# A change to a kernel

A Trainium2 kernel in Tile for eight cores. Each change is traced through the code before it is run; then its result is given, and at the end why.

## The inputs

From the reference program:

~~~python
kernel_name = 'mk_decoder_preln_d1_seqx_r8_404d3a'
~~~

The reference program's inputs, by name, type and shape, before any split over the cores:

~~~text
x: bfloat16 [4, 256, 256]
ctx_2048: bfloat16 [4, 256, 256]
L0_attn_w_qkv: bfloat16 [768, 256]
L0_attn_w_o: bfloat16 [256, 256]
L0_ffn_w1: bfloat16 [1024, 256]
L0_ffn_b1: bfloat16 [1024]
L0_ffn_w2: bfloat16 [256, 1024]
L0_ffn_b2: bfloat16 [256]
~~~

## The kernel

This version passes the check below. Lines that stand in the diff are not repeated here, as marked.

~~~python
import numpy as np
import ml_dtypes
from concourse import mybir
import concourse.bass as bass
from concourse.libnrt import PhysicalAddress, get_dma_mask_from_physical, logical_to_physical_core_id
A = mybir.AluOpType
F = mybir.ActivationFunctionType
X = mybir.AxisListType.X
f32 = mybir.dt.float32
bf = mybir.dt.bfloat16
i32 = mybir.dt.int32
ET = mybir.EngineType
MAGIC = 12582912.0
NEG = -1.0e9
SC32 = float(1.0 / np.sqrt(np.float32(32.0)))
RLO, RHI = 1.0e-20, 1.0e25
SAFE_BITS = int(np.float32(128 * 24).view(np.int32))
def input_shard_spec():
    return {
        "x": (("core_a", "core_b"), None, None),
        "ctx_2048": (("core_a", "core_b"), None, None),
    }
def kernel(tc, ins, outs):
    nc = tc.nc
    V, S, T, G, SP = nc.vector, nc.scalar, nc.tensor, nc.gpsimd, nc.sync
    x, ctx = ins["x"], ins["ctx_2048"]
# ... lines 27 to 45 stand in the diff
        tc.tile_pool(name="pb", bufs=1, space=bass.MemoryType.PSUM) as pb,
        tc.tile_pool(name="pt", bufs=2, space=bass.MemoryType.PSUM) as pt,
    ):
        def bank(tag, name):
            return pb.tile([128, 512], f32, tag=tag, name=name)
        def tbank(tag, name):
            return pb.tile([128, 8, 128], bf, tag=tag, name=name)
        cpv = lambda d, s: V.tensor_copy(d, s)
        cps = lambda d, s: S.activation(d, s, F.Copy)
        sgn = lambda d, s: S.activation(d, s, F.Sign)
# ... lines 56 to 74 stand in the diff
            hid = SP.partition_id() % 2
            cst = cp.tile([128, 256], bf, name="cst")
            SP.dma_start(out=cst[:], in_=cn_d[bass.ds(hid, 1), :, :].rearrange("o p k -> (o p) k"))
            xo = cp.tile([128, 256], bf, name="xo")
            cx = cp.tile([128, 256], bf, name="cx")
            for t, s in ((xo, x), (cx, ctx)):
                src = s[0, :, :].rearrange("(j h r) d -> h j r d", h=2, r=32)[bass.ds(hid, 1)]
                SP.dma_start(out=t[:], in_=src.rearrange("o j r d -> (o j) r d"))
            wot = cp.tile([128, 2, 256], bf, name="wot")
            SP.dma_start(out=wot[:], in_=wo[:, :].rearrange("(t p) d -> p t d", p=128))
            w1t = cp.tile([128, 8, 256], bf, name="w1t")
# ... lines 86 to 98 stand in the diff
            V.memset(oneb[:], 1.0)
            Vs = cp.tile([128, 2, 16, 17], bf, name="Vs")
# ... lines 101 to 196 stand in the diff
                for t in range(2):
                    T.transpose(pwo[:, 2 * dt + t, :], wot[:, t, 128 * dt:128 * dt + 128], ident)
            for nb in range(2):
                T.transpose(pwo[:, 4 + nb, :], cx[:, 128 * nb:128 * nb + 128], ident)
            cpv(woT[:].rearrange("p a b c -> p (a b c)"), pwo[:, 0:4, :].rearrange("p a b -> p (a b)"))
            cpv(cxT[:, :, :, 0:32], pwo[:, 4:6, :].rearrange("p n (g c) -> p n g c", g=4))
            w1T = cp.tile([128, 2, 8, 128], bf, name="w1T")
            w2T = cp.tile([128, 8, 2, 128], bf, name="w2T")
            def w1half(dt):
                p = pt.tile([128, 8, 128], bf, tag="pt", name="pw1")
                for t in range(8):
                    T.transpose(p[:, t, :], w1t[:, t, 128 * dt:128 * dt + 128], ident)
                return lambda: sgn(w1T[:, dt, :, :], p[:])
            def w2half(hh):
                p = pt.tile([128, 8, 128], bf, tag="pt", name="pw2")
                for o in range(4):
                    for t in range(2):
                        T.transpose(p[:, 2 * o + t, :], w2t[:, t, 128 * (4 * hh + o):128 * (4 * hh + o) + 128], ident)
                return lambda: sgn(w2T[:, 4 * hh:4 * hh + 4, :, :].rearrange("p a b c -> p (a b) c"), p[:])
            wab = cp.tile([128, 2, 2048], bf, name="wab")
            wsum = cp.tile([128, 2], f32, name="wsum")
            wmean = cp.tile([128, 2], f32, name="wmean")
            junk = cp.tile([128, 512], bf, name="junk")
            def absw(i, src):
                V.tensor_scalar(wab[:, i, :].bitcast(i32), src.bitcast(i32), 0x7FFF7FFF, None, A.bitwise_and)
            def sumw(i, p, k):
                T.matmul(p[:], oneM[:], wab[:, i, 512 * k:512 * k + 512], start=k == 0, stop=k == 3)
            def sumw2(i, p):
                S.activation(junk[:], p[:], F.Copy, accum_out=wsum[:, i:i + 1])
            absw(0, w1t[:].rearrange("p a b -> p (a b)"))
            absw(1, w2t[:].rearrange("p a b -> p (a b)"))
# ... lines 228 to 253 stand in the diff
            rc = cp.tile([128, 24], f32, name="rc")
            V.reciprocal(rc[:, 0:16], av[:, :, 16])
            cxa = cp.tile([128, 256], bf, name="cxa")
# ... lines 257 to 303 stand in the diff
                    for nb in range(2):
# ... lines 305 to 401 stand in the diff
                V.tensor_scalar(r127[:], r[:], 127.0, None, A.mult)
# ... lines 403 to 442 stand in the diff
                sc = bank("s%d" % p, "sc")
                T.matmul(sc[:, 0:256], QTz[r0:r0 + 32, et, par, :], KT[r0:r0 + 32, et, :], start=True, stop=True)
                sm = wp.tile([128, 256], f32, tag="sm", name="sm")
                V.scalar_tensor_tensor(sm[:], sc[:, 0:256], 0.25, maskb[:], A.mult, A.add)
                nm = wp.tile([128, 1], f32, tag="nm", name="nm")
                V.tensor_reduce(nm[:], sm[:], X, A.max, negate=True)
                e = wp.tile([128, 256], bf, tag="e", name="e")
                su = wp.tile([128, 1], f32, tag="su", name="su")
                S.activation(e[:], sm[:], F.Exp, bias=nm[:], accum_out=su[:])
                rc1 = wp.tile([128, 1], f32, tag="rc", name="rc1")
                V.reciprocal(rc1[:], su[:])
                eT = wp.tile([128, 2, 128], bf, tag="eT", name="eT")
                pe = pt.tile([128, 8, 128], bf, tag="pt", name="pe")
                for kt in range(2):
                    T.transpose(pe[:, kt, :], e[:, 128 * kt:128 * kt + 128], ident)
                cpv(eT[:], pe[:, 0:2, :])
                o = bank("mm", "o")
                for kt in range(2):
                    T.matmul(o[:, 0:16], eT[:, kt, :], Vs[:, kt, h, 0:16], start=kt == 0, stop=kt == 1)
# ... lines 462 to 478 stand in the diff
                    V.tensor_scalar(nms[:], nm[:], SC32, None, A.mult)
                    e = wp.tile([128, 256], bf, tag="e", name="e")
                    su = wp.tile([128, 1], f32, tag="su", name="su")
                    S.activation(e[:], sc[:, 0:256], F.Exp, bias=nms[:], scale=SC32, accum_out=su[:])
                    rc1 = wp.tile([128, 1], f32, tag="rc", name="rc1")
                    V.reciprocal(rc1[:], su[:])
                    eT = wp.tile([128, 2, 128], bf, tag="eT", name="eT")
                    pe = pt.tile([128, 8, 128], bf, tag="pt", name="pe")
                    for nb in range(2):
                        T.transpose(pe[:, nb, :], e[:, 128 * nb:128 * nb + 128], ident)
                    cpv(eT[:], pe[:, 0:2, :])
                    o = bank("mm", "o")
# ... lines 491 to 498 stand in the diff
                rank = arm.logical % 8
                if rank == 0:
                    total = 0
                    for r in range(1, 8):
                        src = logical_to_physical_core_id(arm.logical + r, arm.node_id_4, trn_type="TRN2")
                        total += bin(get_dma_mask_from_physical(src, int(arm) % 128)).count("1")
                    cc.wait_entry_barrier(synchronizes=[gd[:, :, :]])
                    cc.wait_inc(recv, total, acquire=[gd[:, :, :]])
                    SP.dma_start(out=out[0, :, :].rearrange("(j h r) d -> h j r d", h=2, r=32)[0], in_=mine[:])
                    SP.dma_start(out=out[1:4, :, :].rearrange("b (p s) d -> (b p) (s d)", s=8),
                                 in_=gd[1:4, :, :].rearrange("b (p s) d -> (b p) (s d)", s=8))
                    SP.dma_start(out=out[0, :, :].rearrange("(j h r) d -> h j r d", h=2, r=32)[1],
                                 in_=gd[0, :, :].rearrange("(j h r) d -> h j r d", h=2, r=32)[1])
                else:
                    dst = logical_to_physical_core_id(arm.logical - rank, arm.node_id_4, trn_type="TRN2")
                    pa0 = PhysicalAddress.from_phys(dst, node_id=arm.node_id_4)
                    mask = get_dma_mask_from_physical(int(arm) % 128, dst)
                    cc.remote_dma(gd[rank // 2, :, :].rearrange("(j h r) d -> h j r d", h=2, r=32)[rank % 2], mine[:], remote_sem=recv,
                                  pid=pa0.pnc, routing_id=pa0.rid, dma_engine_mask=mask)
~~~

## The check

Each version is built for the chip and then run in the instruction-level simulator with its race detector on. The run must end, and the outputs must be finite and agree with the reference within bounds. A version can fail by a data race, a semaphore race, a deadlock, NaN or inf, wrong values, a read of memory that it has not written, or a refusal by the build. The simulator fills memory that was never written with NaN and refuses most reads of bytes that still belong to an earlier tile. Tile gives a tile its slot at its first write; tiles of one tag take their slots in the order in which the code first writes them, while other ready work may be reordered; a deadlock over slots is found when the kernel is built.

## Change 1, to the kernel above

~~~diff
--- before.py
+++ after.py
@@ -27,19 +27,23 @@
     wqkv, wo = ins["L0_attn_w_qkv"], ins["L0_attn_w_o"]
     w1, b1, w2, b2 = ins["L0_ffn_w1"], ins["L0_ffn_b1"], ins["L0_ffn_w2"], ins["L0_ffn_b2"]
     out = outs[0]
-    id_np = np.zeros((128, 160), np.float32)
-    id_np[:, 0:128] = np.eye(128)
-    id_np[np.arange(128), 128 + np.arange(128) % 32] = 1.0
-    id_d = nc.inline_tensor(id_np.astype(ml_dtypes.bfloat16), name="id_d")
-    cn = np.zeros((2, 128, 256), np.float32)
     mb_np = np.zeros((2, 128, 256), np.float32)
     for h in range(2):
         for p in range(128):
             mb_np[h, p, 64 * (p // 32) + 32 * h + p % 32 + 1:] = NEG
-            for s in range(2):
-                cn[h, p, 128 * s + 64 * s + 32 * h + p % 32 + 1:128 * s + 128] = NEG
-    cn_d = nc.inline_tensor(cn.astype(ml_dtypes.bfloat16), name="cn_d")
+    cn_np = mb_np.copy()
+    cn_np[:, 0:64, 128:256] = 0.0
+    cn_d = nc.inline_tensor(cn_np.astype(ml_dtypes.bfloat16), name="cn_d")
     mask_d = nc.inline_tensor(mb_np, name="mask_d")
+    ce_np = np.zeros((128, 2, 259), np.float32)
+    for mb in range(2):
+        ce_np[:, mb, 2:258] = -1.0 / 256
+        ce_np[np.arange(128), mb, 2 + 128 * mb + np.arange(128)] += 1.0
+    ce_np[:, :, 258] = 1.0 / 256
+    ce_d = nc.inline_tensor(ce_np.astype(ml_dtypes.bfloat16), name="ce_d")
+    ef = np.array([np.sqrt(256e-11 / (1.0 + 1e-6)), 1e-5 * 16 * np.sqrt(1e-11)])
+    ef_hi = ef.astype(ml_dtypes.bfloat16).astype(np.float64)
+    ef_lo = (ef - ef_hi).astype(ml_dtypes.bfloat16).astype(np.float64)
     with (
         tc.tile_pool(name="c", bufs=1) as cp,
         tc.tile_pool(name="w", bufs=2) as wp,
@@ -56,19 +60,22 @@
         gd = nc.dram_tensor("gd", (4, 256, 256), bf)
         mine = cp.tile([128, 256], bf, name="mine")
         with tc.manual_schedule():
+            nhalf = cp.tile([128, 2], f32, name="nhalf")
+            V.memset(nhalf[:], -0.5)
             warm = cp.tile([128, 512], bf, name="warm")
             V.memset(warm[:], 0.0)
-            nhalf = cp.tile([128, 2], f32, name="nhalf")
-            V.memset(nhalf[:], -0.5)
+            epsb = cp.tile([128, 1], f32, name="epsb")
+            V.memset(epsb[:], 1e-5)
             dum = cp.tile([128, 1], f32, name="dum")
+            ident_t = cp.tile([128, 128], bf, name="ident_t")
+            ident = ident_t[:]
+            G.memset(ident, 0.0)
+            G.affine_select(out=ident, in_=ident, compare_op=A.not_equal, fill=1.0, base=0, pattern=[[-1, 128]], channel_multiplier=1)
             xa = cp.tile([128, 2, 256], bf, name="xa")
             SP.dma_start(out=xa[:], in_=x[0, :, :].rearrange("(t p) d -> p t d", p=128))
             wq = cp.tile([128, 6, 256], bf, name="wq")
             S.dma_start(out=wq[:, 0:4, :], in_=wqkv[0:512, :].rearrange("(t p) d -> p t d", p=128))
-            idt = cp.tile([128, 160], bf, name="idt")
-            SP.dma_start(out=idt[:], in_=id_d[:, :])
             S.dma_start(out=wq[:, 4:6, :], in_=wqkv[512:768, :].rearrange("(t p) d -> p t d", p=128))
-            ident = idt[:, 0:128]
             S.add_instruction(mybir.InstLoadActFuncSet(act_func_set_id=6, name=nc.get_next_instruction_name(), engine=ET.Activation))
             S.activation(dum[:], nhalf[:, 0:1], F.Exp)
             hv = V.partition_id() % 2
@@ -86,13 +93,11 @@
             SP.dma_start(out=w1t[:], in_=w1[:, :].rearrange("(t p) d -> p t d", p=128))
             w2t = cp.tile([128, 2, 1024], bf, name="w2t")
             SP.dma_start(out=w2t[:], in_=w2[:, :].rearrange("(t p) d -> p t d", p=128))
+            cen_t = cp.tile([128, 2, 259], bf, name="cen_t")
+            SP.dma_start(out=cen_t[:], in_=ce_d[:, :, :])
             b1r = cp.tile([128, 1024], bf, name="b1r")
-            G.memset(b1r[:], 0.0)
-            SP.dma_start(out=b1r[0:2, :], in_=b1[:].unsqueeze(0).broadcast_to((2, 1024)))
             b2b = cp.tile([128, 256], bf, name="b2b")
-            SP.dma_start(out=b2b[:], in_=b2[:].unsqueeze(0).broadcast_to((128, 256)))
             maskb = cp.tile([128, 256], f32, name="maskb")
-            SP.dma_start(out=maskb[:], in_=mask_d[bass.ds(hid, 1), :, :].rearrange("o p k -> (o p) k"))
             wqTz = cp.tile([128, 2, 2, 2, 128], bf, name="wqTz")
             V.memset(wqTz[:], 0.0)
             oneb = cp.tile([128, 1], bf, name="oneb")
@@ -101,96 +106,113 @@
             V.memset(Vs[:, :, :, 16:17], 1.0)
             cxT = cp.tile([128, 2, 4, 33], bf, name="cxT")
             V.memset(cxT[:, :, :, 32:33], 1.0)
-            E2 = cp.tile([128, 4, 2, 2, 128], bf, name="E2")
-            V.memset(E2[:, :, :, :, 0:64], 0.0)
-            xcp = cp.tile([128, 258], f32, name="xcp")
-            xc = xcp[:, 1:257]
-            V.memset(xcp[:, 0:1], float(np.sqrt(256e-11 / (1.0 + 1e-6))))
-            V.memset(xcp[:, 257:258], float(1e-5 * 16 * np.sqrt(1e-11)))
-            hh = cp.tile([128, 1025], f32, name="hh")
-            V.memset(hh[:, 1024:1025], float(np.sqrt(1024e-6)))
-            ams = cp.tile([128, 5], f32, name="ams")
-            V.memset(ams[:, 4:5], float(1e-5 * 32 * 1e-3))
+            z = cp.tile([128, 259], bf, name="z")
+            zlo = cp.tile([128, 259], bf, name="zlo")
+            for i in range(2):
+                V.memset(z[:, i:i + 1], float(ef_hi[i]))
+                V.memset(zlo[:, i:i + 1], float(ef_lo[i]))
+            hh = cp.tile([128, 1029], f32, name="hh")
+            V.memset(hh[:, 0:1], float(np.sqrt(1024e-6)))
+            V.memset(hh[:, 1028:1029], float(1e-5 * 32 * 1e-3))
+            E2 = cp.tile([128, 16, 128], bf, name="E2")
+            G.memset(E2[:, :, 0:64], 0.0)
+            oneM = cp.tile([128, 128], bf, name="oneM")
+            G.memset(oneM[:], 1.0)
             hl = cp.tile([128, 128], bf, name="hl")
-            V.memset(hl[:], 0.0)
-            oneM = cp.tile([128, 128], bf, name="oneM")
-            V.memset(oneM[:], 1.0)
+            G.memset(hl[:], 0.0)
+            G.memset(b1r[:], 0.0)
+            SP.dma_start(out=b1r[0:2, :], in_=b1[:].unsqueeze(0).broadcast_to((2, 1024)))
+            SP.dma_start(out=b2b[:], in_=b2[:].unsqueeze(0).broadcast_to((128, 256)))
+            SP.dma_start(out=maskb[:], in_=mask_d[bass.ds(hid, 1), :, :].rearrange("o p k -> (o p) k"))
             def dummy(n, d):
                 for i in range(n):
                     T.matmul(d[:], warm[:, 0:128], warm[:], start=True, stop=True)
-            dummy(7, bank("s3", "dm"))
+            dummy(6, bank("s0", "dm"))
             st1 = cp.tile([128, 2, 6], f32, name="st1")
             mv1 = cp.tile([128, 2, 2], f32, name="mv1")
             rr = cp.tile([128, 2], f32, name="rr1")
-            def rsq(dst, var, eps):
+            def rstd(dst, var):
+                lv = wp.tile([128, 2], f32, tag="lv", name="lv")
                 n = dst.shape[1]
-                ve = wp.tile([128, 2], f32, tag="ve", name="ve")
-                V.tensor_scalar(ve[:, 0:n], var, eps, None, A.add)
-                G.tensor_tensor(dst, ve[:, 0:n], nhalf[:, 0:n], A.pow)
+                S.activation(lv[:, 0:n], var, F.Ln, bias=epsb[:])
+                S.activation(dst, lv[:, 0:n], F.Exp, scale=-0.5)
             V.bn_stats(st1[:, 0, :], xa[:, 0, :])
             V.bn_stats(st1[:, 1, :], xa[:, 1, :])
             V.bn_aggr(mv1[:, 0, :], st1[:, 0, :])
             V.bn_aggr(mv1[:, 1, :], st1[:, 1, :])
-            rsq(rr[:], mv1[:, :, 1], 1e-5)
+            xm = cp.tile([128, 2, 256], bf, name="xm")
+            for t in range(2):
+                V.tensor_scalar(xm[:, t, :], xa[:, t, :], mv1[:, t, 0:1], None, A.subtract)
+            rstd(rr[:], mv1[:, :, 1])
             wqT = cp.tile([128, 2, 4, 128], bf, name="wqT")
-            pqw = tbank("s0", "pqw")
-            pkw = pt.tile([128, 8, 128], bf, tag="pt", name="pkw")
-            pvw = pt.tile([128, 8, 128], bf, tag="pt", name="pvw")
-            for pw_, e0 in ((pqw, 0), (pkw, 2), (pvw, 4)):
+            def wtr(p, e0):
                 for i in range(2):
                     for dt in range(2):
-                        T.transpose(pw_[:, 2 * dt + i, :], wq[:, e0 + i, 128 * dt:128 * dt + 128], ident)
-                if e0 == 0:
-                    p4 = pqw[:, 0:4, :].rearrange("p (d e) (a b c) -> p d (e a) b c", d=2, b=2, c=16)
-                    for par in range(2):
-                        cps(wqTz[:, :, par, :, :].rearrange("p d e (a b c) -> p d (e a) b c", b=2, c=16)[:, :, :, par, :],
-                            p4[:, :, :, par, :])
-                else:
-                    cps(wqT[:, :, e0 - 2:e0, :], pw_[:, 0:4, :].rearrange("p (d e) c -> p d e c", d=2))
+                        T.transpose(p[:, 2 * dt + i, :], wq[:, e0 + i, 128 * dt:128 * dt + 128], ident)
+            pqw = tbank("po", "pqw")
+            pkw = pt.tile([128, 8, 128], bf, tag="pt", name="pkw")
+            pvw = tbank("s3", "pvw")
+            pxn = tbank("mm", "pxn")
+            wtr(pqw, 0)
+            p4 = pqw[:, 0:4, :].rearrange("p (d e) (a b c) -> p d (e a) b c", d=2, b=2, c=16)
+            for par in range(2):
+                cps(wqTz[:, :, par, :, :].rearrange("p d e (a b c) -> p d (e a) b c", b=2, c=16)[:, :, :, par, :],
+                    p4[:, :, :, par, :])
+            wtr(pkw, 2)
+            cps(wqT[:, :, 0:2, :], pkw[:, 0:4, :].rearrange("p (d e) c -> p d e c", d=2))
             xn = cp.tile([128, 2, 256], bf, name="xn")
             for t in range(2):
-                V.tensor_scalar(xn[:, t, :], xa[:, t, :], mv1[:, t, 0:1], rr[:, t:t + 1], A.subtract, A.mult)
-            pxn = tbank("mm", "pxn")
+                V.tensor_scalar(xn[:, t, :], xm[:, t, :], rr[:, t:t + 1], None, A.mult)
             for t in range(2):
                 for dt in range(2):
                     T.transpose(pxn[:, 2 * dt + t, :], xn[:, t, 128 * dt:128 * dt + 128], ident)
+            wtr(pvw, 4)
+            cps(wqT[:, :, 2:4, :], pvw[:, 0:4, :].rearrange("p (d e) c -> p d e c", d=2))
             xnT = cp.tile([128, 2, 256], bf, name="xnT")
             xnTo = cp.tile([128, 2, 128], bf, name="xnTo")
             V.tensor_copy(xnT[:].rearrange("p a b -> p (a b)"), pxn[:, 0:4, :].rearrange("p a b -> p (a b)"))
             V.tensor_copy(xnTo[:].rearrange("p a (o j r) -> p (a j) o r", o=1, r=32),
                           pxn[:, 0:4, :].rearrange("p a (j t r) -> p (a j) t r", t=2, r=32)[:, :, bass.ds(hv, 1), :])
-            i32b = idt[:, 128:160].unsqueeze(1).broadcast_to((128, 4, 32))
+            def mask1(u):
+                sc = bank("s%d" % u, "sc1")
+                T.matmul(sc[:], cst[:, 0:128], ident.unsqueeze(1).broadcast_to((128, 4, 128)), start=True, stop=False)
+                return sc
+            sc1 = [mask1(u) for u in range(3)]
             KT = cp.tile([128, 2, 256], bf, name="KT")
             QTz = cp.tile([128, 2, 2, 128], bf, name="QTz")
-            pk = pt.tile([128, 512], f32, tag="pt", name="pk")
-            for et in range(2):
+            E1 = cp.tile([128, 16, 128], bf, name="E1")
+            def kmm(et, pk):
                 for dt in range(2):
-                    T.matmul(pk[:, 256 * et:256 * et + 256], wqT[:, dt, et, :], xnT[:, dt, :], start=dt == 0, stop=dt == 1)
-            cps(KT[:].rearrange("p a b -> p (a b)"), pk[:])
-            for et in range(2):
-                pq = pt.tile([128, 512], f32, tag="pt", name="pq0") if et == 0 else bank("mm", "pq1")
+                    T.matmul(pk[:, 0:256], wqT[:, dt, et, :], xnT[:, dt, :], start=dt == 0, stop=dt == 1)
+                cps(KT[:, et, :], pk[:, 0:256])
+            def qmm(et, pq):
                 for par in range(2):
                     c0 = 128 * par
                     for dt in range(2):
                         T.matmul(pq[:, c0:c0 + 128], wqTz[:, dt, par, et, :], xnTo[:, dt, :], start=dt == 0, stop=dt == 1)
-                (cps if et else cpv)(QTz[:, et, :, :].rearrange("p a b -> p (a b)"), pq[:, 0:256])
-            pv = bank("po", "pv")
+                cpv(QTz[:, et, :, :].rearrange("p a b -> p (a b)"), pq[:, 0:256])
+            def score1(u):
+                et = u // 2
+                for pp in range(2):
+                    r0 = 32 * (2 * (u % 2) + pp)
+                    T.matmul(sc1[u][:, 256 * pp:256 * pp + 256], KT[r0:r0 + 32, et, 0:128],
+                             QTz[r0:r0 + 32, et, :, :].rearrange("p a b -> p (a b)"), start=False, stop=pp == 1)
+                S.activation(E1[:, 4 * u:4 * u + 4, :].rearrange("p a c -> p (a c)"), sc1[u][:], F.Exp, scale=0.25)
+            kmm(0, pt.tile([128, 512], f32, tag="pt", name="pk0"))
+            qmm(0, pt.tile([128, 512], f32, tag="pt", name="pq0"))
+            kmm(1, bank("po", "pk1"))
+            qmm(1, bank("mm", "pq1"))
+            sc1.append(mask1(3))
+            score1(0)
+            score1(1)
+            pv = pt.tile([128, 512], f32, tag="pt", name="pv")
             for kt in range(2):
                 for dt in range(2):
                     T.matmul(pv[:, 256 * kt:256 * kt + 256], xnT[:, dt, 128 * kt:128 * kt + 128],
                              wqT[:, dt, 2:4, :].rearrange("p a b -> p (a b)"), start=dt == 0, stop=dt == 1)
             V.tensor_copy(Vs[:, :, :, 0:16], pv[:].rearrange("p (k h d) -> p k h d", k=2, h=16))
-            E1 = cp.tile([128, 4, 2, 2, 128], bf, name="E1")
-            for p in range(4):
-                r0 = 32 * p
-                sc = bank("s%d" % p, "sc1")
-                for et in range(2):
-                    T.matmul(sc[:, 256 * et:256 * et + 256], KT[r0:r0 + 32, et, 0:128],
-                             QTz[r0:r0 + 32, et, :, :].rearrange("p a b -> p (a b)"), start=et == 0, stop=False)
-                for s in range(2):
-                    T.matmul(sc[:].rearrange("p (h j r) -> p h j r", h=4, r=32)[:, :, s, :],
-                             cst[r0:r0 + 32, 128 * s:128 * s + 128], i32b[r0:r0 + 32], start=False, stop=s == 1)
-                S.activation(E1[:, p, :, :, :].rearrange("p a b c -> p (a b c)"), sc[:], F.Exp, scale=0.25)
+            score1(2)
+            score1(3)
             woT = cp.tile([128, 2, 2, 128], bf, name="woT")
             pwo = pt.tile([128, 8, 128], bf, tag="pt", name="pwo")
             for dt in range(2):
@@ -228,26 +250,21 @@
             pav = bank("mm", "pav")
             av = pav[:, 0:272].rearrange("p (h d) -> p h d", d=17)
             po = bank("po", "po")
-            for p in range(4):
-                r0 = 32 * p
-                sc = bank("s%d" % p, "sc2")
-                for et in range(2):
-                    T.matmul(sc[:, 128 * et:128 * et + 128], KT[r0:r0 + 32, et, 128:256],
-                             QTz[r0:r0 + 32, et, :, 64:128], start=et == 0, stop=False)
-                for s in range(2):
-                    T.matmul(sc[:, 0:256].rearrange("p (h j r) -> p h j r", h=4, r=32)[:, :, s, :],
-                             cst[r0:r0 + 32, 128 * s:128 * s + 128], i32b[r0:r0 + 32], start=False, stop=s == 1)
-                S.activation(E2[:, p, :, :, 64:128].rearrange("p a b c -> p (a b) c"),
-                             sc[:, 0:256].rearrange("p (a c) -> p a c", c=64), F.Exp, scale=0.25)
-                if p == 0:
+            for u in range(4):
+                sc = bank("s%d" % u, "sc2")
+                T.matmul(sc[:, 0:256], cst[:, 128:256], ident[:, 64:128].unsqueeze(1).broadcast_to((128, 4, 64)), start=True, stop=False)
+                et = u // 2
+                for pp in range(2):
+                    r0 = 32 * (2 * (u % 2) + pp)
+                    T.matmul(sc[:, 128 * pp:128 * pp + 128], KT[r0:r0 + 32, et, 128:256],
+                             QTz[r0:r0 + 32, et, :, 64:128], start=False, stop=pp == 1)
+                S.activation(E2[:, 4 * u:4 * u + 4, 64:128], sc[:, 0:256].rearrange("p (a c) -> p a c", c=64), F.Exp, scale=0.25)
+                if u == 0:
                     sg1a = w1half(0)
             T.matmul(po[:, 0:256], ident, xo[:], start=True, stop=False)
-            for p in range(4):
-                for et in range(2):
-                    for par in range(2):
-                        h = et * 8 + p * 2 + par
-                        T.matmul(av[:, h, :], E1[:, p, et, par, :], Vs[:, 0, h, :], start=True, stop=False)
-                        T.matmul(av[:, h, :], E2[:, p, et, par, :], Vs[:, 1, h, :], start=False, stop=True)
+            for h in range(16):
+                T.matmul(av[:, h, :], E1[:, h, :], Vs[:, 0, h, :], start=True, stop=False)
+                T.matmul(av[:, h, :], E2[:, h, :], Vs[:, 1, h, :], start=False, stop=True)
             sg1b = w1half(1)
             sg1a()
             sg1b()
@@ -257,47 +274,58 @@
             V.tensor_tensor(cxa[:].rearrange("p (h d) -> p h d", d=16), av[:, :, 0:16],
                             rc[:, 0:16].unsqueeze(2).broadcast_to((128, 16, 16)), A.mult)
             cxaT = cp.tile([128, 2, 128], bf, name="cxaT")
-            def oproj(po, stop):
-                for dt in range(2):
-                    T.matmul(po[:, 0:256], cxaT[:, dt, :], woT[:, dt, :, :].rearrange("p a b -> p (a b)"), start=False,
-                             stop=stop and dt == 1)
-            def cxat():
+            def oproj(po):
                 p = tbank("s0", "pcx")
                 for dt in range(2):
                     T.transpose(p[:, dt, :], cxa[:, 128 * dt:128 * dt + 128], ident)
                 cpv(cxaT[:].rearrange("p a b -> p (a b)"), p[:, 0:2, :].rearrange("p a b -> p (a b)"))
-            z = cp.tile([128, 256], bf, name="z")
+                for dt in range(2):
+                    T.matmul(po[:, 0:256], cxaT[:, dt, :], woT[:, dt, :, :].rearrange("p a b -> p (a b)"), start=False,
+                             stop=dt == 1)
             cxr = cp.tile([128, 256], bf, name="cxr")
             mvz = cp.tile([128, 2], f32, name="mvz")
-            def ln2(po):
+            def ln2(po, first):
                 st = wp.tile([128, 6], f32, tag="st", name="st")
                 r = wp.tile([128, 1], f32, tag="r", name="r")
                 V.bn_stats(st[:], po[:, 0:256])
                 V.bn_aggr(mvz[:], st[:])
-                rsq(r[:], mvz[:, 1:2], 1e-5)
-                V.tensor_scalar(z[:], po[:, 0:256], mvz[:, 0:1], None, A.subtract)
+                if first:
+                    rstd(r[:], mvz[:, 1:2])
+                else:
+                    ve = wp.tile([128, 1], f32, tag="ve", name="ve")
+                    V.tensor_scalar(ve[:], mvz[:, 1:2], 1e-5, None, A.add)
+                    G.tensor_tensor(r[:], ve[:], nhalf[:, 0:1], A.pow)
+                V.tensor_scalar(z[:, 2:258], po[:, 0:256], mvz[:, 0:1], None, A.subtract)
                 V.tensor_scalar(cxr[:], cx[:], r[:], None, A.mult)
-            cxat()
-            oproj(po, True)
+                V.scalar_tensor_tensor(zlo[:, 2:258], po[:, 0:256], mvz[:, 0:1], z[:, 2:258], A.subtract, A.subtract)
+                V.tensor_copy(z[:, 258:259], mvz[:, 0:1])
+                V.tensor_tensor(zlo[:, 258:259], mvz[:, 0:1], z[:, 258:259], A.subtract)
+            oproj(po)
             sg2a = w2half(0)
             sg2b = w2half(1)
-            sg2a()
-            ln2(po)
+            dummy(2, bank("s0", "dm"))
+            ln2(po, True)
             EX = cp.tile([128, 4, 2, 256], bf, name="EX")
             prx = bank("mm", "prx")
             rx = prx[:, 0:264].rearrange("p (m g c) -> p m g c", m=2, g=4)
+            xr = cp.tile([128, 2, 4, 32], bf, name="xr")
             scx = []
             for g in (1, 2, 3, 0):
                 r0 = 32 * g
                 sc = bank("s%d" % g, "scx")
                 for nb in range(2):
-                    T.matmul(sc[:, 256 * nb:256 * nb + 256], cxr[r0:r0 + 32, 128 * nb:128 * nb + 128], z[r0:r0 + 32, :],
+                    T.matmul(sc[:, 256 * nb:256 * nb + 256], cxr[r0:r0 + 32, 128 * nb:128 * nb + 128], z[r0:r0 + 32, 2:258],
                              start=True, stop=True)
                 scx.append((g, sc))
-            px = bank("po", "px")
-            T.matmul(px[:, 0:256], ident, xo[:], start=True, stop=False)
-            oproj(px, False)
-            pws = pt.tile([128, 512], f32, tag="pt", name="pws")
+            def cen(tag):
+                pc = bank(tag, "pc")
+                T.matmul(pc[:, 0:259], ident, z[:], start=True, stop=False)
+                T.matmul(pc[:, 0:259], ident, zlo[:], start=False, stop=False)
+                return pc
+            def xadd(pc):
+                for mb in range(2):
+                    T.matmul(pc[:, 0:259], xr[:, mb, :, :].rearrange("p g c -> p (g c)"), cen_t[:, mb, :], start=False, stop=mb == 1)
+            pcs = []
             for i, (g, sc) in enumerate(scx):
                 S.activation(EX[:, g, :, :].rearrange("p a b -> p (a b)"), sc[:], F.Exp, scale=SC32)
                 for mb in range(2):
@@ -305,97 +333,102 @@
                         T.matmul(rx[:, mb, g, :], EX[:, g, nb, 128 * mb:128 * mb + 128], cxT[:, nb, g, :],
                                  start=nb == 0, stop=nb == 1)
                 if i < 2:
-                    sumw(0, pws, i)
-            sumw(0, pws, 2)
-            sumw(0, pws, 3)
+                    pcs.append(cen("s%d" % g))
+            pws = bank("s3", "pws")
+            for k in range(4):
+                sumw(0, pws, k)
             S.activation(dum[:], EX[:, 0, 1, 255:256], F.Gelu)
+            sumw2(0, pws)
             V.reciprocal(rc[:, 16:24].rearrange("p (m g) -> p m g", m=2), rx[:, :, :, 32])
-            xr = cp.tile([128, 2, 4, 32], bf, name="xr")
             V.tensor_tensor(xr[:], rx[:, :, :, 0:32],
                             rc[:, 16:24].rearrange("p (m g) -> p m g", m=2).unsqueeze(3).broadcast_to((128, 2, 4, 32)), A.mult)
-            def xadd(po):
-                for mb in range(2):
-                    T.matmul(po[:, 256:257], xr[:, mb, :, :].rearrange("p g c -> p (g c)"), oneb[:], start=False, stop=False)
-                for mb in range(2):
-                    T.matmul(po[:, 128 * mb:128 * mb + 128], xr[:, mb, :, :].rearrange("p g c -> p (g c)"), ident,
-                             start=False, stop=mb == 1)
-            xadd(px)
-            pws2 = pt.tile([128, 512], f32, tag="pt", name="pws2")
+            fw = cp.tile([128, 2], f32, name="fw")
+            def wm(i):
+                V.tensor_scalar(wmean[:, i:i + 1], wsum[:, i:i + 1], 1.0 / (1024 * 256), 1.0 / 127.0, A.mult, A.mult)
+            def wf(i):
+                V.tensor_scalar(fw[:, i:i + 1], wmean[:, i:i + 1], 1e-5, None, A.mult)
+            wm(0)
+            xadd(pcs[0])
+            xadd(pcs[1])
+            pws2 = bank("s0", "pws2")
             for k in range(4):
                 sumw(1, pws2, k)
-            dummy(2, bank("mm", "dm"))
+            wf(0)
             cl = cp.tile([128, 24], f32, name="cl")
             eq = cp.tile([128, 24], bf, name="eq")
             G.tensor_scalar(cl[:], rc[:], RLO, RHI, A.max, A.min)
             rvs = []
-            def ffn(po, first):
-                m2 = wp.tile([128, 1], f32, tag="m2", name="m2")
-                V.scalar_tensor_tensor(m2[:], po[:, 256:257], 1.0 / 256, mvz[:, 0:1], A.mult, A.add)
-                V.tensor_scalar(xc, po[:, 0:256], m2[:], None, A.subtract)
+            def ffn(pcs, first):
+                pca, pcb = pcs
+                am = wp.tile([128, 1], f32, tag="am", name="am")
+                V.tensor_reduce(am[:], pca[:, 1:258], X, A.max, apply_absolute_value=True)
                 vs = wp.tile([128, 1], f32, tag="vs", name="vs")
-                sq = wp.tile([128, 257], bf, tag="sq", name="sq")
-                S.activation(sq[:], xcp[:, 0:257], F.Square, scale=float(np.sqrt(1.0 + 1e-6)), accum_out=vs[:])
-                am = wp.tile([128, 1], f32, tag="am", name="am")
-                V.tensor_reduce(am[:], xcp[:, 1:258], X, A.max, apply_absolute_value=True)
-                if first:
-                    sumw2(0, pws)
+                sq = wp.tile([128, 258], bf, tag="sq", name="sq")
+                S.activation(sq[:], pcb[:, 0:258], F.Square, scale=float(np.sqrt(1.0 + 1e-6)), accum_out=vs[:])
+                if first:
+                    sg2a()
                     sg2b()
-                    V.tensor_scalar(wmean[:, 0:1], wsum[:, 0:1], 1.0 / (1024 * 256), 1.0 / 127.0, A.mult, A.mult)
                 r = wp.tile([128, 1], f32, tag="qr", name="qr")
                 V.reciprocal(r[:], am[:])
+                amw = wp.tile([128, 1], f32, tag="amw", name="amw")
+                V.tensor_tensor(amw[:], am[:], wmean[:, 0:1], A.mult)
                 g1 = wp.tile([128, 1], f32, tag="g1", name="g1")
                 G.tensor_tensor(g1[:], vs[:], nhalf[:, 0:1], A.pow)
                 t = wp.tile([128, 256], f32, tag="qt", name="qt")
-                V.tensor_scalar(t[:], xc, r[:], 127.0, A.mult, A.mult)
-                if first:
-                    V.tensor_tensor(eq[:], cl[:], rc[:], A.is_equal)
+                V.tensor_scalar(t[:], pca[:, 2:258], r[:], 127.0, A.mult, A.mult)
+                m2 = wp.tile([128, 1], f32, tag="m2", name="m2")
+                V.tensor_copy(m2[:], pca[:, 258:259])
                 xq = wp.tile([128, 256], bf, tag="xq", name="xq")
                 V.tensor_scalar(xq[:], t[:], MAGIC, MAGIC, A.add, A.subtract)
                 a1 = wp.tile([128, 1], f32, tag="a1", name="a1")
-                V.tensor_scalar(a1[:], am[:], g1[:], 1e-5, A.mult, A.max)
-                p = tbank("s3", "pxq")
+                V.tensor_scalar(a1[:], amw[:], g1[:], fw[:, 0:1], A.mult, A.max)
+                p = tbank("mm", "pxq")
                 for dt in range(2):
                     T.transpose(p[:, dt, :], xq[:, 128 * dt:128 * dt + 128], ident)
-                V.tensor_tensor(a1[:], a1[:], wmean[:, 0:1], A.mult)
+                ia = wp.tile([128, 1], f32, tag="ia", name="ia")
+                V.reciprocal(ia[:], a1[:])
                 xqT = wp.tile([128, 2, 128], bf, tag="xqT", name="xqT")
                 cpv(xqT[:].rearrange("p a b -> p (a b)"), p[:, 0:2, :].rearrange("p a b -> p (a b)"))
-                ia = wp.tile([128, 1], f32, tag="ia", name="ia")
-                V.reciprocal(ia[:], a1[:])
                 V.tensor_copy(hl[:, 0:1], ia[:])
                 V.tensor_tensor(hl[:, 1:2], ia[:], hl[:, 0:1], A.subtract)
                 hlT = wp.tile([128, 128], bf, tag="hlT", name="hlT")
                 hsq = wp.tile([128, 1025], bf, tag="hsq", name="hsq")
                 ssq = wp.tile([128, 1], f32, tag="ssq", name="ssq")
-                if first:
-                    pw = bank("mm", "pw")
-                    T.matmul(pw[0:1, 8:32], oneb[:], eq[:], start=True, stop=True)
-                    fl0 = cp.tile([1, 24], f32, name="fl0")
-                    fl = cp.tile([1, 1], f32, name="fl")
-                    S.activation(fl0[:], pw[0:1, 8:32], F.Copy, accum_out=fl[:])
-                phs = [bank("s0", "ph0"), bank("s1", "ph1")]
+                phs = [bank("po", "ph0"), bank("s2", "ph1")]
                 def ff1(c):
                     for dt in range(2):
                         T.matmul(phs[c][:], xqT[:, dt, :], w1T[:, dt, 4 * c:4 * c + 4, :].rearrange("p a b -> p (a b)"),
                                  start=dt == 0, stop=False)
                 def ffb(c):
                     T.matmul(phs[c][:], hlT[:], b1r[:, 512 * c:512 * c + 512], start=False, stop=True)
+                if first:
+                    V.tensor_tensor(eq[:], cl[:], rc[:], A.is_equal)
                 ff1(0)
-                ph2 = tbank("s2", "ph2")
+                ph2 = tbank("s3", "ph2")
                 T.transpose(ph2[:, 0, :], hl[:], ident)
                 cpv(hlT[:], ph2[:, 0, :])
                 ff1(1)
                 ffb(0)
                 ffb(1)
-                if first:
-                    rvs.append(nc.values_load(fl[:].bitcast(i32), engines=(ET.PE, ET.Activation, ET.DVE, ET.Pool),
-                                              skip_runtime_bounds_check_because="any bit pattern is only compared with a constant"))
-                    dummy(7, bank("mm", "dm"))
+                xb = wp.tile([128, 256], f32, tag="xb", name="xb")
+                V.scalar_tensor_tensor(xb[:], pca[:, 2:258], m2[:], b2b[:], A.add, A.add)
+                if first:
+                    pw = pt.tile([128, 512], f32, tag="pt", name="pw")
+                    T.matmul(pw[0:1, 0:24], oneb[:], eq[:], start=True, stop=True)
+                    fl0 = cp.tile([1, 24], f32, name="fl0")
+                    fl = cp.tile([1, 1], f32, name="fl")
+                    rvs.append((pw, fl0, fl))
+                    dummy(8, bank("mm", "dm"))
                 for c in range(4):
-                    S.activation(hh[:, 256 * c:256 * c + 256], phs[c // 2][:, 256 * (c % 2):256 * (c % 2) + 256], F.Gelu, scale=a1[:])
-                    V.tensor_reduce(ams[:, c:c + 1], hh[:, 256 * c:256 * c + 256], X, A.max, apply_absolute_value=True)
-                S.activation(hsq[:], hh[:], F.Square, accum_out=ssq[:])
+                    c0 = 1 + 256 * c
+                    S.activation(hh[:, c0:c0 + 256], phs[c // 2][:, 256 * (c % 2):256 * (c % 2) + 256], F.Gelu, scale=a1[:])
+                    if c < 3:
+                        V.tensor_reduce(hh[:, 1025 + c:1026 + c], hh[:, c0:c0 + 256], X, A.max, apply_absolute_value=True)
+                if first:
+                    S.activation(fl0[:], pw[0:1, 0:24], F.Copy, accum_out=fl[:])
+                S.activation(hsq[:], hh[:, 0:1025], F.Square, accum_out=ssq[:])
                 am2 = wp.tile([128, 1], f32, tag="am2", name="am2")
-                V.tensor_reduce(am2[:], ams[:], X, A.max)
+                V.tensor_reduce(am2[:], hh[:, 769:1029], X, A.max, apply_absolute_value=True)
                 r = wp.tile([128, 1], f32, tag="qr", name="qr")
                 V.reciprocal(r[:], am2[:])
                 r127 = wp.tile([128, 1], f32, tag="r127", name="r127")
@@ -403,40 +436,43 @@
                 t = wp.tile([128, 1024], f32, tag="qt2", name="qt2")
                 hq = wp.tile([128, 1024], bf, tag="hq", name="hq")
                 hqT = wp.tile([128, 8, 128], bf, tag="hqT", name="hqT")
-                NV, NA = 384, 640
-                V.tensor_scalar(t[:, 0:NA], hh[:, 0:NA], r[:], 127.0, A.mult, A.mult)
-                S.activation(t[:, NA:1024], hh[:, NA:1024], F.Copy, scale=r127[:], bias=MAGIC)
-                V.tensor_scalar(hq[:, 0:NV], t[:, 0:NV], MAGIC, MAGIC, A.add, A.subtract)
-                V.tensor_scalar(hq[:, NV:NA], t[:, NV:NA], MAGIC, MAGIC, A.add, A.subtract)
+                NB, NA = 384, 768
+                V.tensor_scalar(t[:, 0:NA], hh[:, 1:1 + NA], r[:], 127.0, A.mult, A.mult)
+                S.activation(t[:, NA:1024], hh[:, 1 + NA:1025], F.Copy, scale=r127[:], bias=MAGIC)
+                V.tensor_scalar(hq[:, 0:NB], t[:, 0:NB], MAGIC, MAGIC, A.add, A.subtract)
+                V.tensor_scalar(hq[:, NB:NA], t[:, NB:NA], MAGIC, MAGIC, A.add, A.subtract)
                 S.activation(hq[:, NA:1024], t[:, NA:1024], F.Copy, bias=-MAGIC)
-                pa_ = tbank("mm", "phqa")
+                pa_ = pt.tile([128, 8, 128], bf, tag="pt", name="phqa")
                 pb_ = pt.tile([128, 8, 128], bf, tag="pt", name="phqb")
-                py = [bank("s2", "py0"), bank("s3", "py1")]
-                for i in range(5):
-                    T.transpose(pa_[:, i, :], hq[:, 128 * i:128 * i + 128], ident)
-                cpv(hqT[:, 0:5, :].rearrange("p a b -> p (a b)"), pa_[:, 0:5, :].rearrange("p a b -> p (a b)"))
-                for i in range(5, 8):
-                    T.transpose(pb_[:, i - 5, :], hq[:, 128 * i:128 * i + 128], ident)
-                cps(hqT[:, 5:8, :].rearrange("p a b -> p (a b)"), pb_[:, 0:3, :].rearrange("p a b -> p (a b)"))
+                py = [bank("s3", "py0"), bank("mm", "py1")]
+                ga, gb = (0, 1, 2), (6, 7, 3, 4, 5)
+                for i, o in enumerate(ga):
+                    T.transpose(pa_[:, i, :], hq[:, 128 * o:128 * o + 128], ident)
+                cps(hqT[:, 0:3, :].rearrange("p a b -> p (a b)"), pa_[:, 0:3, :].rearrange("p a b -> p (a b)"))
+                for i, o in enumerate(gb):
+                    T.transpose(pb_[:, i, :], hq[:, 128 * o:128 * o + 128], ident)
+                cpv(hqT[:, 3:8, :].rearrange("p a b -> p (a b)"), pb_[:, 0:5, :].rearrange("p a b -> p (a b)"))
                 if first:
                     sumw2(1, pws2)
-                for t in range(2):
-                    for o in range(8):
-                        T.matmul(py[t][:, 0:128], hqT[:, o, :], w2T[:, o, t, :], start=o == 0, stop=o == 7)
+                for os in (ga, gb):
+                    for t in range(2):
+                        for o in os:
+                            T.matmul(py[t][:, 0:128], hqT[:, (ga + gb).index(o), :], w2T[:, o, t, :], start=o == ga[0], stop=o == gb[-1])
                 g2 = wp.tile([128, 1], f32, tag="g2", name="g2")
                 G.tensor_tensor(g2[:], ssq[:], nhalf[:, 0:1], A.pow)
-                xb = wp.tile([128, 256], f32, tag="xb", name="xb")
-                V.tensor_tensor(xb[:], po[:, 0:256], b2b[:], A.add)
                 a2 = wp.tile([128, 1], f32, tag="a2", name="a2")
                 V.tensor_scalar(a2[:], am2[:], g2[:], 1e-5, A.mult, A.max)
                 if first:
-                    V.tensor_scalar(wmean[:, 1:2], wsum[:, 1:2], 1.0 / (1024 * 256), 1.0 / 127.0, A.mult, A.mult)
+                    wm(1)
                 V.tensor_tensor(a2[:], a2[:], wmean[:, 1:2], A.mult)
                 for t in range(2):
                     c0 = 128 * t
                     V.scalar_tensor_tensor(mine[:, c0:c0 + 128], py[t][:, 0:128], a2[:], xb[:, c0:c0 + 128], A.mult, A.add)
-            ffn(px, True)
-        with tc.If(rvs[0] < SAFE_BITS):
+            ffn(pcs, True)
+            fl = rvs[0][2]
+            rv = nc.values_load(fl[:].bitcast(i32), engines=(ET.PE, ET.Activation, ET.DVE, ET.Pool),
+                                skip_runtime_bounds_check_because="any bit pattern is only compared with a constant")
+        with tc.If(rv < SAFE_BITS):
             for h in range(16):
                 et, p, par = h // 8, (h % 8) // 2, h % 2
                 r0 = 32 * p
@@ -462,17 +498,13 @@
                 V.tensor_scalar(cxa[:, 16 * h:16 * h + 16], o[:, 0:16], rc1[:], None, A.mult)
             po = bank("po", "pof")
             T.matmul(po[:, 0:256], ident, xo[:], start=True, stop=False)
-            cxat()
-            oproj(po, True)
-            ln2(po)
-            px = bank("po", "pxf")
-            T.matmul(px[:, 0:256], ident, xo[:], start=True, stop=False)
-            oproj(px, False)
+            oproj(po)
+            ln2(po, False)
             for g in range(4):
                 r0 = 32 * g
                 for mb in range(2):
                     sc = bank("s%d" % g, "sc")
-                    T.matmul(sc[:, 0:256], z[r0:r0 + 32, 128 * mb:128 * mb + 128], cxr[r0:r0 + 32, :], start=True, stop=True)
+                    T.matmul(sc[:, 0:256], z[r0:r0 + 32, 2 + 128 * mb:130 + 128 * mb], cxr[r0:r0 + 32, :], start=True, stop=True)
                     nm = wp.tile([128, 1], f32, tag="nm", name="nm")
                     V.tensor_reduce(nm[:], sc[:, 0:256], X, A.max, negate=True)
                     nms = wp.tile([128, 1], f32, tag="nms", name="nms")
@@ -491,8 +523,10 @@
                     for nb in range(2):
                         T.matmul(o[:, 0:32], eT[:, nb, :], cxT[:, nb, g, 0:32], start=nb == 0, stop=nb == 1)
                     V.tensor_scalar(xr[:, mb, g, :], o[:, 0:32], rc1[:], None, A.mult)
-            xadd(px)
-            ffn(px, False)
+            pcs = [cen("s1"), cen("s2")]
+            for pc in pcs:
+                xadd(pc)
+            ffn(pcs, False)
         with tc.collective(replica_groups=[list(range(8))], shared_outs=[gd[:, :, :]], sems=1) as cc:
             (recv,) = cc.sems
             for arm in tc.SwitchCoreId([ET.Pool, ET.SP], n=256):
~~~

### Trace

1. The diff in order.
   - Constants: `id_d` is gone, `cn_d` is now a per-query mask, and `ce_d` and `ef` are new.
   - Setup: `ident` is built on GpSimd, `epsb` is new, and `idt` is gone. The `b1r`, `b2b` and `maskb` loads move later, and `cen_t` is loaded.
   - `z` and `zlo` become 259 wide, `hh` 1029 wide, and E1/E2 `[128, 16, 128]`.
   - LN1: `rstd` uses Ln and Exp. Weight transposes move to banks `po`, `pt`, `s3`, and `pxn` to `mm`.
   - Scores 1: `mask1` and `score1` put four heads in bank `s%d` % u. Scores 2 have the same shape.
   - `ln2`, `cen` and `xadd`: centring by matmul into `s1` and `s2`.
   - `pws` goes to `s3`, `pws2` to `s0`. ffn banks: `pxq` mm, `ph0` po, `ph1` s2, `ph2` s3, `py` s3 and mm, `pw` and `phqa` pt.
   - ffn arithmetic, the hqT order, the place of `values_load`, and the fallback follow.

2. Does `ident` hold an identity before PE reads it? `G.memset(ident, 0.0)` is followed by `affine_select` with value p - j: where it is nonzero the 0 stays, else 1.0 is filled. Each partition touches only its own bytes. Tile orders PE behind it. Closed.

3. Is the new mask oriented correctly? With `cst[:, 0:128]` stationary and the identity repeated four times as moving operand, out[m, 128a+n] = cst[n, m], the mask of query n against key m. The scores are KT (keys) by QTz (queries), so rows are keys. For sc2, `ident[:, 64:128]` selects queries 64 to 127, and the rows 0 to 63 set to zero in `cn_np` would not be selected anyway. Head index: u=0, pp=0, par=0 gives 0; u=1, pp=1, par=1 gives 7, with r0 = 96; u=3, pp=1, par=1 gives 15, et=1, r0=96. This matches `h = et * 8 + p * 2 + par`. Values are right.

4. Do the accumulate bits survive? `mask1` has `start=True` over all 512 columns, clearing and then setting every bit of the bank. Both score matmuls use `start=False` on columns 0:256 and 256:512, so both add. No second `start` lands in the bank. That part holds.

5. Which rows of the PE array do the two matmuls of one bank use? The removed code was `sc = bank("s%d" % p, "sc1")` with `r0 = 32 * p`. Every score matmul into bank s_p, the masks `cst[r0:r0 + 32, ...]` included, contracted over the same 32 partitions. For the scores, one bank had one row tile.
   The new line is `r0 = 32 * (2 * (u % 2) + pp)` inside `for pp in range(2)`, both writing `sc1[u]`.
   - u=0: pp=0 reads KT partitions 0 to 31 and writes s0 columns 0:256; pp=1 reads 32 to 63 and writes s0 columns 256:512.
   - u=1: partitions 64 to 95, then 96 to 127, both into s1.
   - u=3: partitions 64 to 95, then 96 to 127, both into s3.
   The stationary operand has 128 columns, so each output covers all four quadrants. The two matmuls are adjacent on the PE queue.

6. Does anything order them? The Trainium skill's "TensorE: Matmul & The Clock Gate" page states that matmuls in different 32-row groups run concurrently in the array, starting about 4 ns apart. Each streams 256 columns, so the two overlap nearly throughout. In-order start and completion does not keep their writes apart. The skill's "PSUM — Partial Sum Buffer" page says different row tiles may not access one bank at the same time and that software must synchronise them; measured, two such writes into one bank and quadrant raise `PSUM_COLLISION` for outputs of 4 or more fp32 columns per matmul. Disjoint columns do not help, since the unit is the bank and quadrant.
   Within one tile, Tile gives two TensorE instructions only queue order, which suffices except across row tiles of one tiling mode. No other-engine instruction sits between pp=0 and pp=1: the single Exp follows both. This suspicion does not close.

7. Does the second score block repeat it? `T.matmul(sc[:, 128 * pp:128 * pp + 128], KT[r0:r0 + 32, et, 128:256], ...)` has the same r0 formula into one bank, for u=0 to 3. So there are eight pairs in all. By contrast scx keeps `bank("s%d" % g)` with `r0 = 32 * g`, one row tile per bank, and the fallback scores keep `s%d` % p.

8. Can a slot cycle be met first, at build?
   - s3: pvw, sc1, sc2, scx, pws, ph2, py0. Each is last read in code before the next is written; `sumw2(0, pws)` comes before ffn.
   - s2: pcs[1] is read by Square before `ff1(1)` writes ph1.
   - s1: pcs[0] is kept through xb, with no successor until the fallback.
   - s0: pws2 is last, read by `sumw2(1, pws2)`.
   - mm: pxn, pq1, pav, prx, pxq, dm, py1 are consecutive.
   - pt: both w2 halves are drained by `sg2a()` and `sg2b()` before `pw`; phqa and phqb follow, and pw is read before phqb needs its slot.
   No cycle is found.

9. Are the new columns written before use? z 0:2 and zlo 0:2 by memset, 2:258 and 258 in `ln2`; hh column 0 and 1028 by memset, 1025 to 1027 by the reduces for c<3, and chunk 3 is 769:1025. `am2` reads 769:1029, all written. `fw` column 0 is written by `wf(0)` before a1. `cen_t` entries 255/256 and -1/256 are exact in bf16.

10. Is the arithmetic kept? Column 258 of pc gives old mean plus mean of the attention update, and `xb` adds it back. `a1` takes wmean in both arms of its max. The order list `(0,1,2,6,7,3,4,5)` is used in both the transposes and `index(o)`. These agree. For Ln with set 6, the skill does not give the set's number; the printed lines show nothing wrong.

11. Weighing: build, slots, values and written bytes all trace clean. The remaining fault is certain in program order: pairs of adjacent matmuls from different row tiles, 0 and 32 or 64 and 96, write one PSUM bank with only queue order between them. It is first met at `score1(0)` in s0. The forecast is a PSUM bank conflict reported as a data race.

Verdict before the run: it fails with a data race (chance of passing: 17 in 100).

### Result

The version failed with a data race.

~~~text
concourse.bass_interp.WorkerRaceCondition: Worker process crashed during simulation: 1 (exit code 1), 2 (exit code 1), 3 (exit code 1), 4 (exit code 1), 5 (exit code 1), 6 (exit code 1), 7 (exit code 1), 8 (exit code 1)
Worker 1 raised bass_rust.PsumBankConflict: PSUM bank conflict (core 0): PE WRITE(sc1_228) and the earlier PE WRITE(sc1_228) both use PSUM bank 0, partitions 0-31, and nothing orders them: the earlier instruction is PE instruction #78 and engine PE is only synchronized with PE instructions through #62. PSUM collision: two Tensor Engine matmuls from different row tiles (stationary operands at SBUF partitions 0 and 32, tiling mode 32x128) write the same PSUM bank quadrant (partitions 0-127 and 0-127) without ordering. The PE array runs different row tiles of one tiling mode concurrently; on trn2 [cut]
Prior Instruction I-259 :  PE Matmult wait:S[DVE_88]>=24 out=[dt.float32@sc1_228_set:[[512, 128], [1, 256]]] in=[dt.bfloat16@QTz_235_set:[[512, 32], [1, 256]], dt.bfloat16@KT_234_set:[[512, 32], [1, 128]]] start_tensor_calc=False stop_tensor_calc=False tile_size=(32, 128) tile_position=(0, 0) ldweights=False  layer=timed_kernel
Current Instruction I-260 :  PE Matmult out=[dt.float32@sc1_228_set+256:[[512, 128], [1, 256]]] in=[dt.bfloat16@QTz_235_set+16384:[[512, 32], [1, 256]], dt.bfloat16@KT_234_set+16384:[[512, 32], [1, 128]]] start_tensor_calc=False stop_tensor_calc=True tile_size=(32, 128) tile_position=(32, 0) ldweights=False  update:S[PE_88]+=3 layer=timed_kernel
Prior Instruction Traceback:
File "kernel.py", line 206, in kernel
score1(0)
File "kernel.py", line 198, in score1
T.matmul(sc1[u][:, 256 * pp:256 * pp + 256], KT[r0:r0 + 32, et, 0:128],
~~~

## Trying a fix

Steps 5 to 7 found this fault: I-259 at `tile_position=(0, 0)` and I-260 at `(32, 0)` are `score1(0)`'s two `pp` matmuls into `sc1_228`. A repair must give each bank one 32-row group, in both score blocks, and make the head order follow.

~~~diff
--- before.py
+++ after.py
@@ -193,9 +193,8 @@
                 cpv(QTz[:, et, :, :].rearrange("p a b -> p (a b)"), pq[:, 0:256])
             def score1(u):
-                et = u // 2
-                for pp in range(2):
-                    r0 = 32 * (2 * (u % 2) + pp)
-                    T.matmul(sc1[u][:, 256 * pp:256 * pp + 256], KT[r0:r0 + 32, et, 0:128],
-                             QTz[r0:r0 + 32, et, :, :].rearrange("p a b -> p (a b)"), start=False, stop=pp == 1)
+                r0 = 32 * u
+                for et in range(2):
+                    T.matmul(sc1[u][:, 256 * et:256 * et + 256], KT[r0:r0 + 32, et, 0:128],
+                             QTz[r0:r0 + 32, et, :, :].rearrange("p a b -> p (a b)"), start=False, stop=et == 1)
                 S.activation(E1[:, 4 * u:4 * u + 4, :].rearrange("p a c -> p (a c)"), sc1[u][:], F.Exp, scale=0.25)
             kmm(0, pt.tile([128, 512], f32, tag="pt", name="pk0"))
@@ -254,16 +253,16 @@
                 sc = bank("s%d" % u, "sc2")
                 T.matmul(sc[:, 0:256], cst[:, 128:256], ident[:, 64:128].unsqueeze(1).broadcast_to((128, 4, 64)), start=True, stop=False)
-                et = u // 2
-                for pp in range(2):
-                    r0 = 32 * (2 * (u % 2) + pp)
-                    T.matmul(sc[:, 128 * pp:128 * pp + 128], KT[r0:r0 + 32, et, 128:256],
-                             QTz[r0:r0 + 32, et, :, 64:128], start=False, stop=pp == 1)
+                r0 = 32 * u
+                for et in range(2):
+                    T.matmul(sc[:, 128 * et:128 * et + 128], KT[r0:r0 + 32, et, 128:256],
+                             QTz[r0:r0 + 32, et, :, 64:128], start=False, stop=et == 1)
                 S.activation(E2[:, 4 * u:4 * u + 4, 64:128], sc[:, 0:256].rearrange("p (a c) -> p a c", c=64), F.Exp, scale=0.25)
                 if u == 0:
                     sg1a = w1half(0)
             T.matmul(po[:, 0:256], ident, xo[:], start=True, stop=False)
-            for h in range(16):
-                T.matmul(av[:, h, :], E1[:, h, :], Vs[:, 0, h, :], start=True, stop=False)
-                T.matmul(av[:, h, :], E2[:, h, :], Vs[:, 1, h, :], start=False, stop=True)
+            for i in range(16):
+                h = 8 * (i // 2 % 2) + 2 * (i // 4) + i % 2
+                T.matmul(av[:, h, :], E1[:, i, :], Vs[:, 0, h, :], start=True, stop=False)
+                T.matmul(av[:, h, :], E2[:, i, :], Vs[:, 1, h, :], start=False, stop=True)
             sg1b = w1half(1)
             sg1a()
~~~

Bank `s%d` % u now takes its score matmuls only from partitions 32u to 32u+31; the mask matmul uses all 128 rows, so it is another tiling mode. All of KT and QTz is issued before `score1(0)`, so order and slots stay as they were. E1 and E2 hold index 4u + 2et + par, which the new `h` inverts over all 16 heads. The remaining risks are a mask-to-score ordering complaint between tiling modes and a later fault that the conflict hid; both look small. Chance of passing: 81 in 100.

The patched version passed the check.

The run bears out the head order in E1 and E2, and the check met no hidden fault; the version was not run on a chip. It is a cure, though no run tested the second block's hunk alone. "A repair must give each bank one 32-row group" is too strong: real ordering would also do. "order and slots stay as they were" leaves out new waits: `score1(0)` and `score1(1)` now also wait for the `et=1` copies.

## Why change 1 failed

The deciding rule is in the Trainium skill's PSUM page: different row tiles of one tiling mode may not write one bank and quadrant unless something orders them. Before the change `r0 = 32 * p` beside `bank("s%d" % p, "sc1")` protected these lines, with one row tile per bank.

A chip would be harmed: the skill measures `PSUM_COLLISION`, status 1004, at 4 or more fp32 columns per matmul; these write 256.

The trace in hindsight. The forecast was right, and for the right cause. Steps 5 and 6 decided it, and step 11 named the call where the message falls.

Step 1 is false in "`pxn` to `mm`": the removed line already read `pxn = tbank("mm", "pxn")`. It is also false in listing `pt` among the banks moved to, since `pkw` stood in `pt` before. It is false again in saying that `zlo` becomes 259 wide: `zlo` is a new tile, and only `z` was widened, from 256. None of these touches the finding.

Step 7's count of eight pairs holds, four in each score block; the failing run stopped before the second block. Step 8's finding is borne out by that run, since a deadlock over slots is found at build and the version reached the simulator. The clean findings of steps 9 and 10 were not reached by the failing run, but the patched version keeps those lines and passes the simulator. Step 10 left the number of the activation set unproven.

To carry over. When a change regroups small-K matmuls so that several share a PSUM bank, list each one's stationary start partition: different row tiles of one tiling mode that write one bank and quadrant can collide even on disjoint columns, unless something more than PE queue order separates them.
